# A change to a kernel

A Trainium2 kernel in Tile for eight cores. Each change is traced through the code before it is run; then its result is given, and at the end why.

## The inputs

From the reference program:

~~~python
kernel_name = 'mk_early_fusion_d1_tok_img1024_r4_6d58b0'
~~~

The reference program's inputs, by name, type and shape, before any split over the cores:

~~~text
x: bfloat16 [64, 3, 96, 96]
txt: bfloat16 [64, 32, 256]
L0_tok_W: bfloat16 [256, 768]
L0_tok_b: bfloat16 [256]
L0_tok_cls_token: bfloat16 [1, 1, 256]
L0_tok_pos_embedding: bfloat16 [1, 37, 256]
L0_attn_Wqkv: bfloat16 [256, 768]
L0_attn_bqkv: bfloat16 [768]
L0_attn_Wout: bfloat16 [256, 256]
L0_attn_bout: bfloat16 [256]
L0_ffn_wg: bfloat16 [256, 8]
L0_ffn_w1: bfloat16 [8, 256, 1024]
L0_ffn_b1: bfloat16 [8, 1024]
L0_ffn_w2: bfloat16 [8, 1024, 256]
L0_ffn_b2: bfloat16 [8, 256]
~~~

## The kernel

This version passes the check below. Lines that stand in the diff are not repeated here, as marked.

~~~python
import concourse.bass as bass
import concourse.tile as tile
from concourse import mybir
from concourse.libnrt import TRN2_NUM_CORES_PER_NODE, PhysicalAddress, get_dma_mask_from_physical, logical_to_physical_core_id
from concourse.masks import make_identity
from concourse.kernels.custom_comms.mesh import tile_mesh_allgather_device
F32 = mybir.dt.float32
BF = mybir.dt.bfloat16
U32 = mybir.dt.uint32
ALU = mybir.AluOpType
ACTF = mybir.ActivationFunctionType
AX = mybir.AxisListType
NT = 552
NTP = 640
E = 8
C = 192
CH = 96
CAP = 1104.0
GROUPS = [list(range(8))]
NP = [128, 128, 108, 108, 80]
def local_to_global():
    t = [[b * 69 + 37 + n for b in range(4 * i, 4 * i + 4) for n in range(32)] for i in range(2)]
    t += [[b * 69 + 1 + n for b in bs for n in range(36)] for bs in ((0, 1, 2), (3, 4, 5), (6, 7))]
    t[4] += [b * 69 for b in range(8)]
    return t
def input_shard_spec():
    s = (("core_a", "core_b", "hbm"), None, None)
    return {"x": s + (None,), "txt": s}
def kernel(tc, ins, outs):
    nc = tc.nc
    out = outs[0]
    x, txt = ins["x"], ins["txt"]
    pid = nc.vector.partition_id()
    nc.scalar.preload_act_table_set("natural_log_exp_and_others")
    with tc.sbuf_pool(name="const", bufs=1) as cp, tc.sbuf_pool(name="sb", bufs=1) as sb, \
            tc.tile_pool(name="dr", bufs=1, space=bass.MemoryType.DRAM) as dr, \
            tc.sbuf_pool(name="pP", bufs=2) as pPool:
        ea_cm = tc.sbuf_pool(name="ea", bufs=1)
        ea = ea_cm.__enter__()
        xs = [ea.tile([96, 768], BF, name=f"xs{c}") for c in range(3)]
# ... lines 41 to 61 stand in the diff
        nc.sync.dma_start(out=Wout[:], in_=ins["L0_attn_Wout"].rearrange("(c p) e -> p c e", p=128))
        wg = sb.tile([128, 2, 8], BF, name="wg")
        nc.sync.dma_start(out=wg[:], in_=ins["L0_ffn_wg"].rearrange("(c p) e -> p c e", p=128))
        b2 = sb.tile([8, 256], BF, name="b2")
        nc.sync.dma_start(out=b2[:], in_=ins["L0_ffn_b2"][:, :])
        w1 = [sb.tile([128, 2, 1024], BF, name=f"w1_{e}") for e in range(E)]
        w2 = [sb.tile([128, 8, 256], BF, name=f"w2_{e}") for e in range(E)]
        for e in range(E):
            nc.sync.dma_start(out=w1[e][:], in_=ins["L0_ffn_w1"][e].rearrange("(c p) h -> p c h", p=128))
# ... lines 71 to 79 stand in the diff
        eps = cp.tile([128, 1], F32, name="eps")
        nc.vector.memset(eps[:], 1e-5)
        S = ea.tile([39, 3, 128], BF, name="S")
        nc.gpsimd.memset(S[:], 0.0)
        def pick(ap, pattern, base):
            nc.gpsimd.affine_select(out=ap, in_=ap, pattern=pattern, compare_op=ALU.not_equal, fill=1.0, base=base,
                                    channel_multiplier=1)
        for j, nb in enumerate((3, 3, 2)):
            sv = S[:, j, 0:36 * nb].rearrange("k (b n) -> k b n", b=nb)
            pick(sv, [[0, nb], [-1, 36]], -1)
# ... lines 90 to 95 stand in the diff
            nc.gpsimd.iota(ap, pattern=pattern, base=base, channel_multiplier=0, allow_small_or_imprecise_dtypes=True)
        iota(origr[:, 0:2, :].rearrange("p t (b n) -> p (t b) n", b=4), [[69, 8], [1, 32]], 37)
        for j, nb in enumerate((3, 3, 2)):
            iota(origr[:, 2 + j, 0:36 * nb].rearrange("p (b n) -> p b n", b=nb), [[69, nb], [1, 36]], 1 + 207 * j)
# ... lines 100 to 117 stand in the diff
        iota8 = cp.tile([128, 8], F32, name="iota8")
        iota(iota8[:], [[1, 8]], 0)
        iotap = cp.tile([128, 2], F32, name="iotap")
        nc.gpsimd.iota(iotap[:], pattern=[[CH, 2]], base=0, channel_multiplier=1, allow_small_or_imprecise_dtypes=True)
        rmask = cp.tile([128, 8, 8], F32, name="rmask")
        nc.gpsimd.memset(rmask[:], 1.0)
        nc.gpsimd.affine_select(out=rmask[:], in_=rmask[:], pattern=[[1, 8], [-1, 8]], compare_op=ALU.is_gt,
# ... lines 125 to 137 stand in the diff
        VT = sb.tile([128, 2, 33], F32, name="VT")
        wgf = sb.tile([128, 2, 8], F32, name="wgf")
        xnT = ea.tile([128, 2, NTP], BF, name="xnT")
        hres = ea.tile([128, 5, 256], F32, name="hres")
        kvw = ea.tile([128, 5, 256], BF, name="kvw")
        kn = sb.tile([128, 5], F32, name="kn")
        selrk = sb.tile([128, 5, 8], BF, name="selrk")
        qb = ea.tile([128, 2, NTP], BF, name="qb")
        sqq = ea.tile([128, 2, NTP], BF, name="sqq")
        qk = ea.tile([128, 2, NTP], BF, name="qk")
        nc.vector.memset(qk[:, :, 256:NTP], 0.0)
        h2 = ea.tile([128, 5, 256], F32, name="h2")
        h2b = sb.tile([128, 5, 256], BF, name="h2b")
        h2T = ea.tile([128, 5, 2, 128], F32, name="h2T")
        tm = sb.tile([128, 5, 256], BF, name="tm")
        with tc.psum_pool(name="ps", bufs=8) as pp, tc.sbuf_pool(name="wk", bufs=3) as wk:
            def ps(shape, dt, nm):
                return pp.tile(shape, dt, name=nm, tag="ps")
            def rsqrt(out_, in_, bias=None):
                nc.scalar.activation(out=out_, in_=in_, func=ACTF.Ln, **({} if bias is None else {"bias": bias}))
                nc.scalar.activation(out=out_, in_=out_, func=ACTF.Exp, scale=-0.5)
            def stats(src):
                st = wk.tile([128, 6], F32, name="st")
                nc.vector.bn_stats(out=st[:], in_=src)
                mv = wk.tile([128, 2], F32, name="mv")
                nc.vector.bn_aggr(out=mv[:], in_=st[:])
# ... lines 164 to 197 stand in the diff
                        nc.tensor.matmul(qps[:], lhsT=Wqkv[:, c, m * 128:m * 128 + 128], rhs=xnT[:, c, t0:t1],
# ... lines 199 to 219 stand in the diff
                for s in range(2):
# ... lines 221 to 273 stand in the diff
            mv2 = sb.tile([128, 5, 2], F32, name="mv2")
            lg = sb.tile([128, 5, 8], F32, name="lg")
            nc.vector.tensor_copy(out=lg[:], in_=lps[:])
            mx = sb.tile([128, 5, 8], F32, name="mx")
            ix = sb.tile([128, 5, 8], U32, name="ix")
            for i in range(5):
                nc.vector.max(out=mx[:, i, :], in_=lg[:, i, :])
                nc.vector.max_index(out=ix[:, i, :], in_max=mx[:, i, :], in_values=lg[:, i, :])
            ixf = sb.tile([128, 5, 2], F32, name="ixf")
            nc.vector.tensor_copy(out=ixf[:], in_=ix[:, :, 0:2])
            M = sb.tile([128, 5, 2, 8], BF, name="M")
            for k in range(2):
                nc.vector.tensor_tensor(out=M[:, :, k, :], in0=iota8[:].unsqueeze(1).to_broadcast([128, 5, 8]),
                                        in1=ixf[:, :, k:k + 1].to_broadcast([128, 5, 8]), op=ALU.is_equal)
            Ms = sb.tile([128, 5, 8], BF, name="Ms")
            nc.vector.tensor_tensor(out=Ms[:], in0=M[:, :, 0], in1=M[:, :, 1], op=ALU.add)
            rps = ps([128, 5, 8], F32, "rps")
            for i in range(5):
# ... lines 292 to 298 stand in the diff
            nc.vector.tensor_tensor(out=sp[:], in0=rps[:], in1=big[:], op=ALU.add)
            def build_P(e):
                P = pPool.tile([128, 5, C], BF, name="P")
                for i in range(5):
                    nc.vector.tensor_scalar(out=P[:, i, :], in0=iotaC[:], scalar1=sp[:, i, e:e + 1], scalar2=None, op0=ALU.is_equal)
                return P
            for i in range(5):
                st = wk.tile([128, 6], F32, name="st")
                nc.vector.bn_stats(out=st[:], in_=h2[:, i])
                nc.vector.bn_aggr(out=mv2[:, i], in_=st[:])
            rsqrt(rs2[:], mv2[:, :, 1], eps[:])
            nm = sb.tile([128, 5], F32, name="nm")
            nc.vector.scalar_tensor_tensor(out=nm[:], in0=mv2[:, :, 0], scalar=-1.0, in1=rs2[:], op0=ALU.mult, op1=ALU.mult)
            for i in range(5):
# ... lines 313 to 339 stand in the diff
                                     start=False, stop=(i == 4), skip_group_check=True)
            rank = sb.tile([128, 6, 2, 8], F32, name="rank")
            nc.vector.tensor_copy(out=rank[:].rearrange("p i k e -> p i (k e)"), in_=kps[:])
            every = sb.tile([1, 8, 16], F32, name="every")
            mine = sb.tile([1, 16], F32, name="mine")
            nc.vector.tensor_copy(out=mine[:], in_=rank[0:1, 5].rearrange("p k e -> p (k e)"))
            tile_mesh_allgather_device(tc, every[:], mine[:], "R p f -> S p R f", replica_groups=GROUPS)
            mymask = cp.tile([128, 8], F32, name="mymask")
            nc.vector.tensor_copy(out=mymask[:], in_=rmask[:].rearrange("p q r -> p (q r)")[:, bass.ds(pid * 8, 8)])
            onesf = cp.tile([1, 128], F32, name="onesf")
            nc.vector.memset(onesf[:], 1.0)
            dl = sb.tile([128, 5, 8], F32, name="dl")
            nc.vector.tensor_tensor(out=dl[:], in0=mx[:], in1=mx[:, :, 0:1].to_broadcast([128, 5, 8]), op=ALU.subtract)
            nc.vector.tensor_tensor(out=dl[:], in0=dl[:], in1=rs2[:].unsqueeze(2).to_broadcast([128, 5, 8]), op=ALU.mult)
            ex = sb.tile([128, 5, 8], F32, name="ex")
            nc.scalar.activation(out=ex[:], in_=dl[:], func=ACTF.Exp)
            z = sb.tile([128, 5], F32, name="z")
            nc.vector.tensor_reduce(out=z[:], in_=ex[:], axis=AX.X, op=ALU.add)
            s2 = sb.tile([128, 5], F32, name="s2")
            nc.vector.tensor_reduce(out=s2[:], in_=ex[:, :, 0:2], axis=AX.X, op=ALU.add)
            nc.vector.scalar_tensor_tensor(out=s2[:], in0=z[:], scalar=1e-9, in1=s2[:], op0=ALU.mult, op1=ALU.max)
# ... lines 361 to 367 stand in the diff
            evm = sb.tile([128, 8, 16], F32, name="evm")
            nc.vector.tensor_tensor(out=evm[:], in0=ev[:], in1=mymask[:].unsqueeze(2).to_broadcast([128, 8, 16]), op=ALU.mult)
            base = sb.tile([128, 2, 8], F32, name="base")
            nc.vector.tensor_reduce(out=base[:].rearrange("p k e -> p (k e)"), in_=evm[:].rearrange("p r f -> p f r"), axis=AX.X, op=ALU.add)
            t1 = sb.tile([128, 8], F32, name="t1")
            nc.vector.tensor_reduce(out=t1[:], in_=ev[:, :, 0:8].rearrange("p r f -> p f r"), axis=AX.X, op=ALU.add)
            nc.vector.tensor_tensor(out=base[:, 1], in0=base[:, 1], in1=t1[:], op=ALU.add)
            gk = sb.tile([128, 5, 2, 8], F32, name="gk")
            for k in range(2):
                nc.vector.tensor_tensor(out=gk[:, :, k], in0=rank[:, 0:5, k],
                                        in1=base[:, k:k + 1].to_broadcast([128, 5, 8]), op=ALU.add)
                nc.vector.scalar_tensor_tensor(out=gk[:, :, k], in0=gk[:, :, k], scalar=CAP, in1=M[:, 0:5, k], op0=ALU.is_lt, op1=ALU.mult)
                nc.vector.tensor_tensor(out=gk[:, :, k], in0=gk[:, :, k],
                                        in1=gv[:, :, k:k + 1].to_broadcast([128, 5, 8]), op=ALU.mult)
# ... lines 382 to 437 stand in the diff
                                 skip_group_check=True)
                nc.vector.tensor_copy(out=ob[:, i, :], in_=acc[:, i, :])
            allo = fin.tile([128, 8, 1280], BF, name="allo")
            nc.gpsimd.memset(allo[:], 0.0)
            flat = ob[:].rearrange("p i d -> p (i d)")
            with tc.collective(replica_groups=GROUPS, shared_outs=[allo[:]], sems=8) as cc:
                for arm in tc.SwitchCoreId([mybir.EngineType.Pool], n=TRN2_NUM_CORES_PER_NODE):
                    r = arm.logical % 8
                    dst = logical_to_physical_core_id(arm.logical - r)
                    if r:
                        pa = PhysicalAddress.from_phys(dst)
                        cc.remote_dma(allo[:, r, :], flat, remote_sem=cc.sems[r], pid=pa.pnc, routing_id=pa.rid,
                                      dma_engine_mask=get_dma_mask_from_physical(arm.pa.phys, dst))
                    else:
                        cc.wait_entry_barrier(synchronizes=[allo[:]])
                        for s in range(1, 8):
                            m = get_dma_mask_from_physical(logical_to_physical_core_id(arm.logical + s), dst)
                            cc.wait_inc(cc.sems[s], bin(m).count("1"), acquire=[allo[:, s, :]])
            of = out.rearrange("b t d -> (b t) d")
            for r in range(8):
                eng = nc.sync if r % 2 == 0 else nc.scalar
                av = allo[:, r, :].rearrange("p (i d) -> p i d", i=5) if r else ob
                eng.dma_start(out=of[r * NT:r * NT + 512].rearrange("(i p) d -> p i d", p=128), in_=av[:, 0:4, :])
                eng.dma_start(out=of[r * NT + 512:r * NT + NT], in_=av[0:40, 4, :])
~~~

## The check

Each version is built for the chip and then run in the instruction-level simulator with its race detector on. The run must end, and the outputs must be finite and agree with the reference within bounds. A version can fail by a data race, a semaphore race, a deadlock, NaN or inf, wrong values, a read of memory that it has not written, or a refusal by the build. The simulator fills memory that was never written with NaN and refuses most reads of bytes that still belong to an earlier tile. Tile gives a tile its slot at its first write; tiles of one tag take their slots in the order in which the code first writes them, while other ready work may be reordered; a deadlock over slots is found when the kernel is built.

## Change 1, to the kernel above

~~~diff
--- before.py
+++ after.py
@@ -41,21 +41,21 @@
         for c, eng in enumerate((nc.sync, nc.scalar, nc.sync)):
             eng.dma_start(out=xs[c][:], in_=x[:, c].rearrange("b (r s) w -> b r (s w)", s=8))
         T = ea.tile([128, 2, 256], BF, name="T")
-        nc.scalar.dma_start(out=T[:], in_=txt.rearrange("(t b) n d -> (b n) t d", t=2))
         Wn = ea.tile([128, 2, 768], BF, name="Wn")
-        nc.sync.dma_start(out=Wn[:], in_=ins["L0_tok_W"].rearrange("(h p) d -> p h d", p=128))
+        nc.scalar.dma_start(out=Wn[:], in_=ins["L0_tok_W"].rearrange("(h p) d -> p h d", p=128))
+        nc.sync.dma_start(out=T[:], in_=txt.rearrange("(t b) n d -> (b n) t d", t=2))
+        V = ea.tile([39, 256], BF, name="V")
+        nc.scalar.dma_start(out=V[0:37], in_=ins["L0_tok_pos_embedding"][0])
+        nc.gpsimd.dma_start(out=V[37:38], in_=ins["L0_tok_cls_token"][0])
+        nc.gpsimd.dma_start(out=V[38:39], in_=ins["L0_tok_b"].rearrange("(o d) -> o d", o=1))
         Wqkv = ea.tile([128, 2, 768], BF, name="Wqkv")
-        nc.scalar.dma_start(out=Wqkv[:], in_=ins["L0_attn_Wqkv"].rearrange("(c p) e -> p c e", p=128))
+        nc.sync.dma_start(out=Wqkv[:], in_=ins["L0_attn_Wqkv"].rearrange("(c p) e -> p c e", p=128))
         bqkv = ins["L0_attn_bqkv"].rearrange("(o d) -> o d", o=1)
         bkv = ea.tile([1, 512], BF, name="bkv")
         nc.sync.dma_start(out=bkv[:], in_=bqkv[:, 256:768])
-        V = ea.tile([39, 256], BF, name="V")
-        nc.sync.dma_start(out=V[0:37], in_=ins["L0_tok_pos_embedding"][0])
-        nc.scalar.dma_start(out=V[37:38], in_=ins["L0_tok_cls_token"][0])
-        nc.sync.dma_start(out=V[38:39], in_=ins["L0_tok_b"].rearrange("(o d) -> o d", o=1))
         Vb = ea.tile([33, 256], BF, name="Vb")
+        nc.gpsimd.dma_start(out=Vb[32:33], in_=bqkv[:, 0:256])
         nc.sync.dma_start(out=Vb[0:32], in_=ins["L0_ffn_b1"].rearrange("e (j d) -> (e j) d", j=4))
-        nc.sync.dma_start(out=Vb[32:33], in_=bqkv[:, 0:256])
         boutB = ea.tile([128, 256], BF, name="boutB")
         nc.sync.dma_start(out=boutB[:], in_=ins["L0_attn_bout"][:].partition_broadcast(128))
         Wout = ea.tile([128, 2, 256], BF, name="Wout")
@@ -71,9 +71,7 @@
             nc.sync.dma_start(out=w2[e][:], in_=ins["L0_ffn_w2"][e].rearrange("(c p) d -> p c d", p=128))
         ident = cp.tile([128, 128], BF, name="ident")
         make_identity(nc, ident[:])
-        identf = cp.tile([128, 128], F32, name="identf")
-        nc.vector.tensor_copy(out=identf[:], in_=ident[:])
-        ones = cp.tile([128, 128], BF, name="ones")
+        ones = cp.tile([128, 512], BF, name="ones")
         nc.vector.memset(ones[:], 1.0)
         avgf = cp.tile([128, 128], F32, name="avgf")
         nc.vector.memset(avgf[:], 1.0 / 256)
@@ -90,6 +88,8 @@
             pick(sv, [[0, nb], [0, 36]], -38)
         pick(S[:, 2, 72:80], [[0, 8]], 0)
         pick(S[:, 2, 72:80], [[0, 8]], -37)
+        identf = cp.tile([128, 128], F32, name="identf")
+        nc.gpsimd.tensor_copy(out=identf[:], in_=ident[:])
         origr = ea.tile([128, 5, 128], F32, name="origr")
         nc.vector.memset(origr[:], 2000.0)
         def iota(ap, pattern, base):
@@ -100,18 +100,10 @@
         iota(origr[:, 4, 72:80], [[69, 8]], 0)
         otmp = ea.tile([128, 5, 128], F32, name="otmp")
         nc.gpsimd.tensor_tensor(out=otmp[:], in0=origr[:], in1=identf[:].unsqueeze(1).to_broadcast([128, 5, 128]), op=ALU.mult)
-        origc = cp.tile([128, 5], F32, name="origc")
-        nc.vector.tensor_reduce(out=origc[:], in_=otmp[:], axis=AX.X, op=ALU.add)
         iota69 = cp.tile([128, 8], F32, name="iota69")
         iota(iota69[:], [[69, 8]], 0)
-        sel = cp.tile([128, 5, 8], F32, name="sel")
-        sel2 = cp.tile([128, 5, 8], F32, name="sel2")
-        nc.vector.tensor_tensor(out=sel[:], in0=origc[:].unsqueeze(2).to_broadcast([128, 5, 8]),
-                                in1=iota69[:].unsqueeze(1).to_broadcast([128, 5, 8]), op=ALU.subtract)
-        nc.vector.tensor_scalar(out=sel2[:], in0=sel[:], scalar1=69.0, scalar2=None, op0=ALU.is_lt)
-        nc.vector.scalar_tensor_tensor(out=sel[:], in0=sel[:], scalar=0.0, in1=sel2[:], op0=ALU.is_ge, op1=ALU.mult)
         U = cp.tile([128, 128], BF, name="U")
-        nc.gpsimd.affine_select(out=U[:], in_=ones[:], pattern=[[1, 128]], compare_op=ALU.is_gt, fill=0.0,
+        nc.gpsimd.affine_select(out=U[:], in_=ones[:, 0:128], pattern=[[1, 128]], compare_op=ALU.is_gt, fill=0.0,
                                 base=0, channel_multiplier=-1)
         iotaC = cp.tile([128, C], BF, name="iotaC")
         iota(iotaC[:], [[1, C]], 0)
@@ -125,13 +117,22 @@
                                 fill=0.0, base=0, channel_multiplier=0)
         iotaN = ea.tile([128, NTP], F32, name="iotaN")
         iota(iotaN[:], [[1, NTP]], 0)
+        origc = cp.tile([128, 5], F32, name="origc")
         Perm = cp.tile([128, 5, NTP], BF, name="Perm")
-        L = ea.tile([128, 5, NTP], BF, name="L")
-        for i in range(5):
-            nc.gpsimd.tensor_scalar(out=Perm[:, i], in0=iotaN[:], scalar1=origc[:, i:i + 1], scalar2=None, op0=ALU.is_equal)
-        for i in range(5):
-            nc.gpsimd.tensor_scalar(out=L[:, i], in0=origr[:].rearrange("p j q -> p (j q)"), scalar1=origc[:, i:i + 1],
-                                    scalar2=None, op0=ALU.is_gt)
+        L = cp.tile([128, 5, NTP], BF, name="L")
+        sel = cp.tile([128, 5, 8], F32, name="sel")
+        sel2 = cp.tile([128, 5, 8], F32, name="sel2")
+        def order_consts():
+            nc.vector.tensor_reduce(out=origc[:], in_=otmp[:], axis=AX.X, op=ALU.add)
+            nc.vector.tensor_tensor(out=sel[:], in0=origc[:].unsqueeze(2).to_broadcast([128, 5, 8]),
+                                    in1=iota69[:].unsqueeze(1).to_broadcast([128, 5, 8]), op=ALU.subtract)
+            nc.vector.tensor_scalar(out=sel2[:], in0=sel[:], scalar1=69.0, scalar2=None, op0=ALU.is_lt)
+            nc.vector.scalar_tensor_tensor(out=sel[:], in0=sel[:], scalar=0.0, in1=sel2[:], op0=ALU.is_ge, op1=ALU.mult)
+            for i in range(5):
+                nc.gpsimd.tensor_scalar(out=Perm[:, i], in0=iotaN[:], scalar1=origc[:, i:i + 1], scalar2=None, op0=ALU.is_equal)
+            for i in range(5):
+                nc.gpsimd.tensor_scalar(out=L[:, i], in0=origr[:].rearrange("p j q -> p (j q)"), scalar1=origc[:, i:i + 1],
+                                        scalar2=None, op0=ALU.is_gt)
         xq = ea.tile([96, 3, 6, 8, 16], BF, name="xq")
         xT = ea.tile([128, 3, 2, 288], BF, name="xT")
         Wt = ea.tile([128, 6, 256], BF, name="Wt")
@@ -164,34 +165,35 @@
                 rs = wk.tile([128, 1], F32, name="rs")
                 rsqrt(rs[:], mv[:, 1:2], eps[:])
                 return mv, rs
-            kvT = ps([128, 2, 8], F32, "kvT")
-            qnp = ps([128, 5], F32, "qnp")
+            warm = ps([128, 512], F32, "warm")
+            for _ in range(7):
+                nc.tensor.matmul(warm[:], lhsT=ones[:, 0:128], rhs=ones[:], start=True, stop=True)
             def ln_tile(i, src):
                 mv, rs = stats(src)
                 xn = wk.tile([128, 256], BF, name="xn")
                 nc.vector.tensor_scalar(out=xn[:], in0=src, scalar1=mv[:, 0:1], scalar2=rs[:], op0=ALU.subtract, op1=ALU.mult)
+                return xn
+            def ln_transpose(i, xn):
                 tps = ps([128, 2, 128], BF, "tps")
                 for c in range(2):
                     nc.tensor.transpose(tps[:, c, :], xn[:, c * 128:c * 128 + 128], ident[:])
                 nc.scalar.copy(out=xnT[:, :, i * 128:i * 128 + 128], in_=tps[:])
+            def residual(i, src):
                 nc.vector.tensor_tensor(out=hres[:, i], in0=src, in1=boutB[:], op=ALU.add)
-            def kv_tile(i):
+            def kv_mm(i):
                 kvp = ps([128, 512], F32, "kvp")
-                nc.tensor.matmul(kvp[:], lhsT=ones[0:1, :], rhs=bkv[:], start=True, stop=False)
+                nc.tensor.matmul(kvp[:], lhsT=ones[0:1, 0:128], rhs=bkv[:], start=True, stop=False)
                 for c in range(2):
                     nc.tensor.matmul(kvp[:], lhsT=xnT[:, c, i * 128:i * 128 + 128], rhs=Wqkv[:, c, 256:768],
                                      start=False, stop=(c == 1))
-                junk = wk.tile([128, 256], BF, name="junk")
-                nc.scalar.activation(out=junk[:], in_=kvp[:, 0:256], func=ACTF.Square, accum_out=kn[:, i:i + 1])
                 ks = wk.tile([128, 256], BF, name="ks")
                 nc.scalar.copy(out=ks[:], in_=kvp[:, 0:256])
                 nc.vector.tensor_tensor(out=kvw[:, i], in0=ks[:], in1=kvp[:, 256:512], op=ALU.mult)
+                junk = wk.tile([128, 256], BF, name="junk")
+                nc.scalar.activation(out=junk[:], in_=kvp[:, 0:256], func=ACTF.Square, accum_out=kn[:, i:i + 1])
                 rsqrt(kn[:, i:i + 1], kn[:, i:i + 1])
                 nc.vector.tensor_scalar(out=selrk[:, i], in0=sel[:, i], scalar1=kn[:, i:i + 1], scalar2=None, op0=ALU.mult)
-                for c in range(2):
-                    nc.tensor.matmul(kvT[:, c, :], lhsT=kvw[0:NP[i], i, c * 128:c * 128 + 128], rhs=selrk[0:NP[i], i],
-                                     start=(i == 0 and c == 0), stop=(i == 4), skip_group_check=True)
-            def q_cols(t0, t1):
+            def q_mm(t0, t1):
                 for m in range(2):
                     qps = ps([128, t1 - t0], F32, "qps")
                     for c in range(2):
@@ -199,21 +201,9 @@
                                          start=(c == 0), stop=(c == 1))
                     nc.vector.tensor_scalar(out=qb[:, m, t0:t1], in0=qps[:], scalar1=VT[:, m, 32:33], scalar2=None, op0=ALU.add)
                     nc.scalar.activation(out=sqq[:, m, t0:t1], in_=qps[:], func=ACTF.Square, bias=VT[:, m, 32:33])
-                for i in range(t0 // 128, t1 // 128):
-                    for c in range(2):
-                        nc.tensor.matmul(qnp[:, i:i + 1], lhsT=sqq[:, c, i * 128:i * 128 + 128], rhs=ones[:, 0:1],
-                                         start=(i == 0 and c == 0), stop=(c == 1), skip_group_check=True)
-            for i in range(2):
-                ln_tile(i, T[:, i, :])
-            for c in range(3):
-                v = xs[c][:].rearrange("r (s w q) -> r w s q", s=8, w=6)
-                (nc.scalar.copy if c == 1 else nc.vector.tensor_copy)(out=xq[:, c], in_=v)
-            for c in range(2):
-                wps = ps([128, 6, 128], BF, "wps")
-                for q in range(6):
-                    nc.tensor.transpose(wps[:, q, :], Wn[:, c, q * 128:q * 128 + 128], ident[:])
-                nc.scalar.copy(out=Wt[:, :, c * 128:c * 128 + 128], in_=wps[:])
-            for c in range(3):
+            def permute(c, eng):
+                eng(out=xq[:, c], in_=xs[c][:].rearrange("r (s w q) -> r w s q", s=8, w=6))
+            def x_transpose(c):
                 xps = ps([128, 6, 96], BF, "xps")
                 for w in range(6):
                     nc.tensor.transpose(xps[:, w, :], xq[:, c, w].rearrange("r s q -> r (s q)"), ident[0:96, 0:96])
@@ -221,53 +211,101 @@
                     o = xT[:, c, s, :].rearrange("p (r w) -> p r w", w=6)
                     v = xps[:].rearrange("p w (r s) -> p s r w", s=2)[:, s]
                     (nc.vector.tensor_copy if s == 0 else nc.scalar.copy)(out=o, in_=v)
-            vps = ps([128, 2, 34], BF, "vps")
-            for c in range(2):
-                nc.tensor.transpose(vps[:, c, 0:33], Vb[:, c * 128:c * 128 + 128], ident[0:33, 0:33])
-            nc.vector.tensor_copy(out=VT[:], in_=vps[:, :, 0:33])
-            for j, n in enumerate((108, 108, 72)):
+            def w_transpose(c):
+                wps = ps([128, 6, 128], BF, "wps")
+                for q in range(6):
+                    nc.tensor.transpose(wps[:, q, :], Wn[:, c, q * 128:q * 128 + 128], ident[:])
+                nc.scalar.copy(out=Wt[:, 0:3, c * 128:c * 128 + 128], in_=wps[:, 0:3])
+                nc.vector.tensor_copy(out=Wt[:, 3:6, c * 128:c * 128 + 128], in_=wps[:, 3:6])
+            hsrc = {0: T[:, 0, :], 1: T[:, 1, :]}
+            def patches(j):
+                n = (108, 108, 72)[j]
                 hps = ps([128, 256], F32, "hps")
                 nc.tensor.matmul(hps[:], lhsT=S[:, j, :], rhs=V[:], start=True, stop=False, skip_group_check=True)
                 for q in range(6):
                     nc.tensor.matmul(hps[0:n], lhsT=xT[:, q // 2, q % 2, 108 * j:108 * j + n], rhs=Wt[:, q, :],
                                      start=False, stop=(q == 5), skip_group_check=True)
-                ln_tile(2 + j, hps[:])
-                if j == 0:
-                    for i in range(2):
-                        kv_tile(i)
-                    q_cols(0, 256)
-            nc.vector.tensor_copy(out=wgf[:], in_=wg[:])
-            gps = ps([128, 8], F32, "gps")
+                hsrc[2 + j] = hps[:]
+            permute(0, nc.vector.tensor_copy)
+            permute(1, nc.scalar.copy)
+            permute(2, nc.vector.tensor_copy)
+            x_transpose(0)
+            x_transpose(1)
+            x_transpose(2)
+            xn = {}
+            w_transpose(0)
+            w_transpose(1)
+            for i in range(2):
+                xn[i] = ln_tile(i, hsrc[i])
+            patches(0)
+            ln_transpose(0, xn[0])
+            ln_transpose(1, xn[1])
+            xn[2] = ln_tile(2, hsrc[2])
+            patches(1)
+            xn[3] = ln_tile(3, hsrc[3])
+            patches(2)
+            xn[4] = ln_tile(4, hsrc[4])
+            order_consts()
+            vps = ps([128, 2, 34], BF, "vps")
             for c in range(2):
-                nc.tensor.matmul(gps[:], lhsT=avgf[:], rhs=wgf[:, c], start=(c == 0), stop=(c == 1))
-            nc.vector.tensor_tensor(out=wgf[:], in0=wgf[:], in1=gps[:].unsqueeze(1).to_broadcast([128, 2, 8]), op=ALU.subtract)
-            for i in range(2, 5):
-                kv_tile(i)
-            q_cols(256, 640)
-            rq = sb.tile([128, 5], F32, name="rq")
-            rsqrt(rq[:], qnp[:])
+                nc.tensor.transpose(vps[:, c, 0:33], Vb[:, c * 128:c * 128 + 128], ident[0:33, 0:33])
+            nc.vector.tensor_copy(out=VT[:], in_=vps[:, :, 0:33])
+            kv_mm(0)
+            ln_transpose(2, xn[2])
+            residual(2, hsrc[2])
+            kv_mm(1)
+            ln_transpose(3, xn[3])
+            residual(3, hsrc[3])
+            kv_mm(2)
+            ln_transpose(4, xn[4])
+            residual(4, hsrc[4])
+            kv_mm(3)
+            kv_mm(4)
+            q_mm(0, 256)
+            q_mm(256, 640)
+            kvT = ps([128, 2, 8], F32, "kvT")
+            for c in range(2):
+                for i in range(5):
+                    nc.tensor.matmul(kvT[:, c, :], lhsT=kvw[0:NP[i], i, c * 128:c * 128 + 128], rhs=selrk[0:NP[i], i],
+                                     start=(i == 0 and c == 0), stop=(i == 4), skip_group_check=True)
+            qnp = ps([128, 5], F32, "qnp")
+            for i in range(5):
+                for c in range(2):
+                    nc.tensor.matmul(qnp[:, i:i + 1], lhsT=sqq[:, c, i * 128:i * 128 + 128], rhs=ones[:, 0:1],
+                                     start=(i == 0 and c == 0), stop=(c == 1), skip_group_check=True)
             kvs = sb.tile([128, 2, 8], BF, name="kvs")
             nc.vector.tensor_copy(out=kvs[:], in_=kvT[:])
             def times_kv(eng, c, t0, b0, nb, n):
                 f = lambda a: a[:, c, t0:t0 + nb * n].rearrange("p (b n) -> p b n", b=nb)
                 eng.tensor_tensor(out=f(qk), in0=f(qb), in1=kvs[:, c, b0:b0 + nb].unsqueeze(2).to_broadcast([128, nb, n]), op=ALU.mult)
             for c in range(2):
-                times_kv(nc.gpsimd, c, 256, 0, 3, 36)
                 times_kv(nc.vector, c, 0, 0, 8, 32)
+                times_kv(nc.gpsimd, c, 512, 6, 2, 36)
+                times_kv(nc.gpsimd, c, 584, 0, 8, 1)
             for c in range(2):
-                times_kv(nc.gpsimd, c, 384, 3, 3, 36)
-                times_kv(nc.vector, c, 512, 6, 2, 36)
-                times_kv(nc.vector, c, 584, 0, 8, 1)
-            lps = ps([128, 5, 8], F32, "lps")
+                times_kv(nc.vector, c, 256, 0, 3, 36)
+                times_kv(nc.vector, c, 384, 3, 3, 36)
+            rq = sb.tile([128, 5], F32, name="rq")
+            rsqrt(rq[:], qnp[:])
+            for i in range(2):
+                residual(i, hsrc[i])
+            nc.vector.tensor_copy(out=wgf[:], in_=wg[:])
+            gps = ps([128, 8], F32, "gps")
+            for c in range(2):
+                nc.tensor.matmul(gps[:], lhsT=avgf[:], rhs=wgf[:, c], start=(c == 0), stop=(c == 1))
+            nc.vector.tensor_tensor(out=wgf[:], in0=wgf[:], in1=gps[:].unsqueeze(1).to_broadcast([128, 2, 8]), op=ALU.subtract)
             for i in range(5):
                 ops_ = ps([128, 256], F32, "ops_")
                 for c in range(2):
                     nc.tensor.matmul(ops_[:], lhsT=qk[:, c, i * 128:i * 128 + 128], rhs=Wout[:, c, :], start=(c == 0), stop=(c == 1))
                 nc.vector.scalar_tensor_tensor(out=h2[:, i], in0=ops_[:], scalar=rq[:, i:i + 1], in1=hres[:, i], op0=ALU.mult, op1=ALU.add)
+            for i in range(5):
                 hps = ps([128, 2, 128], F32, "h2ps")
                 for c in range(2):
                     nc.tensor.transpose(hps[:, c, :], h2[:, i, c * 128:c * 128 + 128], identf[:])
                 nc.scalar.copy(out=h2T[:, i], in_=hps[:])
+            lps = ps([128, 5, 8], F32, "lps")
+            for i in range(5):
                 for c in range(2):
                     nc.tensor.matmul(lps[:, i, :], lhsT=h2T[:, i, c], rhs=wgf[:, c], start=(c == 0), stop=(c == 1))
             rs2 = sb.tile([128, 5], F32, name="rs2")
@@ -292,7 +330,7 @@
                 nc.tensor.matmul(rps[:, i, :], lhsT=U[:], rhs=Ms[:, i], start=(i == 0), stop=(i == 0), skip_group_check=True)
             for i in range(4):
                 for j in range(i + 1, 5):
-                    nc.tensor.matmul(rps[:, j, :], lhsT=ones[0:NP[i], :], rhs=Ms[0:NP[i], i], start=False, stop=(i == j - 1), skip_group_check=True)
+                    nc.tensor.matmul(rps[:, j, :], lhsT=ones[0:NP[i], 0:128], rhs=Ms[0:NP[i], i], start=False, stop=(i == j - 1), skip_group_check=True)
             big = sb.tile([128, 5, 8], F32, name="big")
             nc.vector.tensor_scalar(out=big[:], in0=Ms[:], scalar1=-1000.0, scalar2=1000.0, op0=ALU.mult, op1=ALU.add)
             sp = sb.tile([128, 5, 8], F32, name="sp")
@@ -313,27 +351,72 @@
                 nc.scalar.activation(out=tm[:, i], in_=h2[:, i], func=ACTF.Identity, scale=rs2[:, i:i + 1], bias=nm[:, i:i + 1])
                 nc.gpsimd.tensor_copy(out=h2b[:, i], in_=h2[:, i])
             Pe = {0: build_P(0)}
+            nc.scalar.preload_act_table_set("gelu_and_others")
+        ea_cm.__exit__(None, None, None)
+        with tc.psum_pool(name="ps2", bufs=1) as pp, tc.psum_pool(name="ps3", bufs=2) as pq, \
+                tc.sbuf_pool(name="ff", bufs=2) as ff, \
+                tc.sbuf_pool(name="fin", bufs=1) as fin:
+            acc = pp.tile([128, 6, 256], F32, name="acc")
+            def gather(e):
+                xps = pp.tile([128, 2, C], F32, name="xps")
+                for c in range(2):
+                    for i in range(5):
+                        nc.tensor.matmul(xps[:, c, :], lhsT=tm[0:NP[i], i, c * 128:c * 128 + 128], rhs=Pe[e][0:NP[i], i, :],
+                                         start=(i == 0), stop=(i == 4))
+                xg = ff.tile([128, 2, C], BF, name="xg")
+                nc.vector.tensor_copy(out=xg[:], in_=xps[:])
+                return xg
+            hTs = {}
+            def layer1(e, xg, part):
+                if part == 0:
+                    hTs[e] = ff.tile([128, 8, C], BF, name="hT")
+                for hc in range(4 * part, 4 * part + 4):
+                    hps = pq.tile([128, C], F32, name="hps")
+                    for c in range(2):
+                        nc.tensor.matmul(hps[:], lhsT=w1[e][:, c, hc * 128:hc * 128 + 128], rhs=xg[:, c, :],
+                                         start=(c == 0), stop=(c == 1))
+                    r = e * 4 + hc // 2
+                    nc.scalar.activation(out=hTs[e][:, hc, :], in_=hps[:], func=ACTF.Gelu, bias=VT[:, hc % 2, r:r + 1])
+            def layer2(e):
+                yps = pp.tile([CH, 2, 256], F32, name="yps")
+                for ch in range(2):
+                    for hc in range(8):
+                        nc.tensor.matmul(yps[:, ch, :], lhsT=hTs[e][:, hc, ch * CH:ch * CH + CH], rhs=w2[e][:, hc, :],
+                                         start=(hc == 0), stop=(hc == 7))
+                yb = ff.tile([CH, 2, 256], BF, name="yb")
+                nc.vector.tensor_copy(out=yb[:], in_=yps[:])
+                return yb
+            def combine(e, yb):
+                PT = ff.tile([CH, 2, NTP], BF, name="PT")
+                for ch in range(2):
+                    nc.vector.scalar_tensor_tensor(out=PT[:, ch, :], in0=spB[:, e, :], scalar=iotap[0:CH, ch:ch + 1],
+                                                   in1=gB[:, e, :], op0=ALU.is_equal, op1=ALU.mult)
+                for i in range(5):
+                    for ch in range(2):
+                        nc.tensor.matmul(acc[:, i, :], lhsT=PT[:, ch, i * 128:i * 128 + 128], rhs=yb[:, ch, :],
+                                         start=False, stop=False, skip_group_check=True)
             def row_bcast(src, nm):
                 sbf = sb.tile([128, 5, 8], BF, name=nm + "b")
                 nc.vector.tensor_copy(out=sbf[:], in_=src[:])
-                tps = [ps([8, 512], F32, nm + "ps0"), ps([8, 128], F32, nm + "ps1")]
                 rowT = sb.tile([8, NTP], BF, name=nm + "T")
-                for t, (a, b) in enumerate(((0, 512), (512, 640))):
+                for a, b in ((0, 320), (320, 640)):
+                    tps = pp.tile([8, 320], F32, name="misc", tag="misc")
                     for i in range(5):
-                        nc.tensor.matmul(tps[t][:], lhsT=sbf[0:NP[i], i], rhs=Perm[0:NP[i], i, a:b], start=(i == 0), stop=(i == 4))
-                    nc.scalar.copy(out=rowT[:, a:b], in_=tps[t][:])
+                        nc.tensor.matmul(tps[:], lhsT=sbf[0:NP[i], i], rhs=Perm[0:NP[i], i, a:b], start=(i == 0), stop=(i == 4))
+                    nc.vector.tensor_copy(out=rowT[:, a:b], in_=tps[:])
                 dd = dr.tile([8, NTP], BF, name=nm + "D")
-                nc.scalar.dma_start(out=dd[:], in_=rowT[:])
+                nc.sync.dma_start(out=dd[:], in_=rowT[:])
                 bb = sb.tile([CH, E, NTP], BF, name=nm + "B")
-                nc.scalar.dma_start(out=bb[:].rearrange("p e t -> p (e t)"),
-                                    in_=dd[:].rearrange("e t -> (e t)").partition_broadcast(CH))
+                for e0, e1 in ((0, 2), (2, 8)):
+                    nc.sync.dma_start(out=bb[:, e0:e1].rearrange("p e t -> p (e t)"),
+                                      in_=dd[e0:e1].rearrange("e t -> (e t)").partition_broadcast(CH))
                 return rowT, bb
-            _, spB = row_bcast(sp, "sp")
-            kps = ps([128, 6, 16], F32, "kps")
+            xg = gather(0)
+            kps = pp.tile([128, 6, 16], F32, name="misc", tag="misc")
             first = True
             Mf = M[:].rearrange("p i k e -> p i (k e)")
             for i in range(5):
-                nc.tensor.matmul(kps[:, 5, :], lhsT=ones[0:NP[i], :], rhs=Mf[0:NP[i], i], start=(i == 0), stop=(i == 4), skip_group_check=True)
+                nc.tensor.matmul(kps[:, 5, :], lhsT=ones[0:NP[i], 0:128], rhs=Mf[0:NP[i], i], start=(i == 0), stop=(i == 4), skip_group_check=True)
             for j in range(5):
                 for i in range(5):
                     nc.tensor.matmul(kps[:, j, :], lhsT=L[0:NP[i], i, j * 128:j * 128 + 128], rhs=Mf[0:NP[i], i],
@@ -361,7 +444,19 @@
             nc.vector.reciprocal(out=s2[:], in_=s2[:])
             gv = sb.tile([128, 5, 2], F32, name="gv")
             nc.vector.tensor_tensor(out=gv[:], in0=ex[:, :, 0:2], in1=s2[:].unsqueeze(2).to_broadcast([128, 5, 2]), op=ALU.mult)
-            evp = ps([128, 128], F32, "evp")
+            _, spB = row_bcast(sp, "sp")
+            layer1(0, xg, 0)
+            l2g = local_to_global()
+            for j in range(5):
+                hit = [i for i in range(5) if any(t // 128 == j for t in l2g[i])]
+                for n, i in enumerate(hit):
+                    nc.tensor.matmul(acc[:, j, :], lhsT=Perm[0:NP[i], i, j * 128:j * 128 + 128], rhs=h2b[0:NP[i], i],
+                                     start=(n == 0 and j % 2 == 0), stop=False, skip_group_check=True)
+            layer1(0, xg, 1)
+            Pe[1] = build_P(1)
+            xg = gather(1)
+            yb = layer2(0)
+            evp = pp.tile([128, 128], F32, name="misc", tag="misc")
             nc.tensor.matmul(evp[:], lhsT=onesf[:], rhs=every[:].rearrange("p r f -> p (r f)"), start=True, stop=True)
             ev = sb.tile([128, 8, 16], F32, name="ev")
             nc.vector.tensor_copy(out=ev[:].rearrange("p r f -> p (r f)"), in_=evp[:])
@@ -382,56 +477,15 @@
             g = sb.tile([128, 5, 8], F32, name="g")
             nc.vector.tensor_tensor(out=g[:], in0=gk[:, :, 0], in1=gk[:, :, 1], op=ALU.add)
             gT, gB = row_bcast(g, "g")
-        ea_cm.__exit__(None, None, None)
-        with tc.psum_pool(name="ps2", bufs=1) as pp, tc.psum_pool(name="ps3", bufs=2) as pq, \
-                tc.sbuf_pool(name="ff", bufs=2) as ff, \
-                tc.sbuf_pool(name="fin", bufs=1) as fin:
-            acc = pp.tile([128, 6, 256], F32, name="acc")
-            l2g = local_to_global()
-            for j in range(5):
-                hit = [i for i in range(5) if any(t // 128 == j for t in l2g[i])]
-                for n, i in enumerate(hit):
-                    nc.tensor.matmul(acc[:, j, :], lhsT=Perm[0:NP[i], i, j * 128:j * 128 + 128], rhs=h2b[0:NP[i], i],
-                                     start=(n == 0 and j % 2 == 0), stop=False, skip_group_check=True)
-            def gather(e):
-                xps = pp.tile([128, 2, C], F32, name="xps")
-                for c in range(2):
-                    for i in range(5):
-                        nc.tensor.matmul(xps[:, c, :], lhsT=tm[0:NP[i], i, c * 128:c * 128 + 128], rhs=Pe[e][0:NP[i], i, :],
-                                         start=(i == 0), stop=(i == 4))
-                xg = ff.tile([128, 2, C], BF, name="xg")
-                nc.vector.tensor_copy(out=xg[:], in_=xps[:])
-                return xg
-            xg = gather(0)
-            pend = None
-            for e in range(E):
+            for e in range(1, E):
+                layer1(e, xg, 0)
+                layer1(e, xg, 1)
+                combine(e - 1, yb)
                 if e + 1 < E:
                     Pe[e + 1] = build_P(e + 1)
-                nxt = gather(e + 1) if e + 1 < E else None
-                hT = ff.tile([128, 8, C], BF, name="hT")
-                for hc in range(8):
-                    hps = pq.tile([128, C], F32, name="hps")
-                    for c in range(2):
-                        nc.tensor.matmul(hps[:], lhsT=w1[e][:, c, hc * 128:hc * 128 + 128], rhs=xg[:, c, :],
-                                         start=(c == 0), stop=(c == 1))
-                    r = e * 4 + hc // 2
-                    nc.scalar.activation(out=hT[:, hc, :], in_=hps[:], func=ACTF.Gelu, bias=VT[:, hc % 2, r:r + 1])
-                yps = pp.tile([CH, 2, 256], F32, name="yps")
-                for ch in range(2):
-                    for hc in range(8):
-                        nc.tensor.matmul(yps[:, ch, :], lhsT=hT[:, hc, ch * CH:ch * CH + CH], rhs=w2[e][:, hc, :],
-                                         start=(hc == 0), stop=(hc == 7))
-                yb = ff.tile([CH, 2, 256], BF, name="yb")
-                nc.vector.tensor_copy(out=yb[:], in_=yps[:])
-                PT = ff.tile([CH, 2, NTP], BF, name="PT")
-                for ch in range(2):
-                    nc.vector.scalar_tensor_tensor(out=PT[:, ch, :], in0=spB[:, e, :], scalar=iotap[0:CH, ch:ch + 1],
-                                                   in1=gB[:, e, :], op0=ALU.is_equal, op1=ALU.mult)
-                for i in range(5):
-                    for ch in range(2):
-                        nc.tensor.matmul(acc[:, i, :], lhsT=PT[:, ch, i * 128:i * 128 + 128], rhs=yb[:, ch, :],
-                                         start=False, stop=False, skip_group_check=True)
-                xg = nxt
+                    xg = gather(e + 1)
+                yb = layer2(e)
+            combine(E - 1, yb)
             ob = fin.tile([128, 5, 256], BF, name="ob")
             for i in range(5):
                 nc.tensor.matmul(acc[:, i, :], lhsT=gT[:, i * 128:i * 128 + 128], rhs=b2[:], start=False, stop=True,
~~~

### Trace

1. The hunks, in diff order.
 - Loads: T, Wn, V, Wqkv and Vb change queue. Rows 37 and 38 of V and row 32 of Vb move to gpsimd.
 - `ones` becomes [128,512]. `identf` moves later, to gpsimd.
 - `origc`, `sel`, `Perm` and `L` are filled in `order_consts()`. `L` moves from `ea` to `cp`.
 - Front end: a `warm` PSUM tile; `ln_tile` is split; `kvT` and `qnp` are filled late; `times_kv` changes engines; the `lps` loop is split.
 - `preload_act_table_set("gelu_and_others")` is added and `ea` exits earlier. The rank, gate and broadcast work moves under pools `ps2`, `ps3`, `ff`, `fin`, with a new PSUM tag `misc`.
 - Expert loop: split into `layer1`, `layer2`, `combine`.

2. Loads. V[0:37], V[37:38] and V[38:39] cover all 39 rows that `S` (39 partitions) contracts with. Vb[0:32] and Vb[32:33] cover 33. The moved rows used sync or scalar into BF tiles before; the Trainium skill says a cast needs SWDGE, and gpsimd is SWDGE, so neither a plain copy nor a cast is refused there. Closed.

3. `ones` with 512 columns: does any `lhsT` still take all of them? kv uses `ones[0:1, 0:128]`, rps `ones[0:NP[i], 0:128]`, kps the same, U `ones[:, 0:128]`; qnp takes `ones[:, 0:1]` as rhs. `warm` uses lhsT 128 columns and rhs 512, giving 2048 B, one bank. All legal. `warm` is never read, so its NaN or value cannot spread.

4. `identf`: `nc.gpsimd.tensor_copy(out=identf[:], in_=ident[:])` precedes `otmp`, its first reader, and both operands are in SBUF. Closed.

5. `order_consts()`: who reads before it is called? `sel` is first read in `kv_mm(0)`, `Perm` in the acc and `row_bcast` matmuls, `L` in kps. The call stands before `vps` and `kv_mm(0)`. Its inputs `otmp`, `iota69`, `iotaN`, `origr` are written above, and `ea` is still open. Closed.

6. `xn` in `wk` (bufs=3) now has five tiles held across calls. Does xn3 lack a slot? Order: xn0, xn1, `patches(0)`, `ln_transpose(0)`, `ln_transpose(1)`, xn2, `patches(1)`, xn3, `patches(2)`, xn4. xn3 needs xn0, last read in `ln_transpose(0)`, already issued. xn4 needs xn1, likewise. Both transposes depend only on earlier work, so there is no cycle.

7. Tag "ps", 8 slots, numbered by first write: warm 1, xps 2-4, wps 5-6, hps(j=0) 7, tps0 8, tps1 9, hps(j=1) 10, hps(j=2) 11, vps 12, kvp0 13, tps2 14, kvp1 15, tps3 16, kvp2 17, tps4 18, kvp3 19, kvp4 20, qps 21-24, kvT 25, qnp 26, gps 27, ops_ 28-32, h2ps 33-37, lps 38, rps 39.
 The long-lived tiles are 7, 10, 11, each held until `residual`. Under rotation tile 15 needs 7, and `residual(2, hsrc[2])` comes before `kv_mm(1)`. Tile 18 needs 10, and `residual(3)` comes before `ln_transpose(4)`. Tile 19 needs 11, and `residual(4)` comes before `kv_mm(3)`. Tile 33 needs kvT, freed by the `kvs` copy; tile 34 needs qnp, freed by `rsqrt(rq...)`. Every releaser is earlier in code than its taker. No deadlock.

8. kvT flags: `start=(i == 0 and c == 0)` with c now outer. c=0,i=0 clears the bank's bits over all four quadrants; c=0 fills columns 0-7 through i=4. c=1,i=0 has start False on columns 8-15, whose bits are clear, so it overwrites, and i=1..4 add. By the Trainium skill's PSUM page one clear per bank with disjoint columns is the legal idiom. qnp likewise: i=0 clears, columns 1-4 overwrite then add. lps uses start per column group, each finished before the next; cleared bits leave data intact.

9. `wps` is read by scalar (0:3) and vector (3:6) in the same bank. Does this collide? Two engines in one bank × quadrant raise PSUM_COLLISION, the PSUM page says. Tile orders any two-engine pair in one bank of a tensor, reads included, so this closes.

10. `times_kv` covers 0-255, 256-363, 384-491, 512-583, 584-591, with batch offsets 0, 0, 3, 6, 0. gpsimd touches qk, qb and kvs only, all SBUF. The gaps come from the qk memset. `residual(0)` and `residual(1)` write hres before h2 reads it. VT is written before `q_mm`. Closed.

11. `ea` exit: which `ea` tiles are read afterwards? gather reads `tm` (sb) and P (pPool); kps reads `L` (cp), `M` (sb), `ones` (cp); row_bcast reads `Perm` (cp); acc reads `h2b` (sb); gates read `mx`, `rs2`, `rmask`, all sb or cp. h2, hres and origr are read only before. None remain.

12. PSUM in the second phase: acc 6144 B = 3 banks; xps 1536 B = 1; yps 2048 B = 1; misc, max 320×4 = 1280 B = 1; hps 768 B padded, two slots = 2. The total is 8 of 8, which fits. SBUF in this phase gains L 6400 B and ones 768 B, while ff (14848 B) and fin (about 23 KB) replace an `ea` that is larger; no limit is near.

13. `misc`, one slot: kps, sp halves (0,320) and (320,640), evp, g halves. kps is freed by the `rank` copy, each half by `rowT`, evp by the `ev` copy, each before the next first write in code. kps: `kps[:, 5]` starts with M=128, clearing the bank, and the other columns overwrite first. The sp tiles start at i=0 with M=8. Closed.

14. Broadcast: `bb[:, e0:e1]` for (0,2) and (2,8) covers e=0..7. `dd` is a tile of `dr`, so the read waits for the write's completion through Tile, not through queue order.

15. Expert schedule. e=0: gather(0), layer1 parts 0 and 1, P1, gather(1), layer2(0). Trip e=1: layer1(1) with xg1, combine(0), P2 takes P0's slot after gather(0), gather(2), layer2(1). Trip e=7: layer1(7) with xg7, combine(6), no gather, layer2(7); then combine(7). hT, xg, yb and PT have two slots each and no more than two are live. spB and gB are assigned before combine(0).

16. acc: is the residual seed still first? The Perm×h2b matmuls precede combine(0); j=0, 2, 4 start the three banks, j=1, 3 overwrite cleared bits; combine adds with start False; `gT`×`b2` comes last. The order holds on the in-order matmul stream.

17. Table sets: Exp follows the gelu preload. The Trainium skill says the back end places a load before every activation that needs one; the kernel already ran Gelu after preloading the ln/exp set. This costs time only.

18. Names: `ps` closes over `pp`, which is rebound, but `ps` is not called in the second phase: kps, evp and tps use `pp.tile`. The `pp` in gather is the new pool.

19. Weighing: no fault found. The riskiest new accesses are the PSUM tiles kept for `residual`, closed by `residual(2, hsrc[2])` standing before `kv_mm(1)`, and the reads after `ea`'s exit, closed by `L = cp.tile(...)`. The forecast is a pass, with residual doubt in the tight eight-bank budget and the unseen internals of the all-gather helper.

Verdict before the run: it passes the check (chance of passing: 83 in 100).

### Result

The version passed the check.

## Why change 1 passed

A near version read memory that it had not written, or went out of bounds:

~~~text
concourse.bass_interp.WorkerFailure: Worker process crashed during simulation: 1 (exit code 1), 2 (exit code 1), 3 (exit code 1), 4 (exit code 1), 5 (exit code 1), 6 (exit code 1), 7 (exit code 1), 8 (exit code 1)
Worker 1 raised RuntimeError: Attempt to read data for psum tensor hps_338 (id: 7) accessed memory that's partially uninitialized
(The other workers' errors are in this exception's `raised`, and on stderr.)
~~~

From that version to this one:

~~~diff
--- before.py
+++ after.py
@@ -222,8 +222,8 @@
                 n = (108, 108, 72)[j]
                 hps = ps([128, 256], F32, "hps")
+                nc.tensor.matmul(hps[:], lhsT=S[:, j, :], rhs=V[:], start=True, stop=False, skip_group_check=True)
                 for q in range(6):
                     nc.tensor.matmul(hps[0:n], lhsT=xT[:, q // 2, q % 2, 108 * j:108 * j + n], rhs=Wt[:, q, :],
-                                     start=(q == 0), stop=False, skip_group_check=True)
-                nc.tensor.matmul(hps[:], lhsT=S[:, j, :], rhs=V[:], start=False, stop=True, skip_group_check=True)
+                                     start=False, stop=(q == 5), skip_group_check=True)
                 hsrc[2 + j] = hps[:]
             permute(0, nc.vector.tensor_copy)
~~~

The place most easily broken is the order of the two kinds of matmul in `patches(j)`. `matmul(hps[:], lhsT=S[:, j, :], rhs=V[:], start=True, ...)` writes all 128 partitions and 256 columns first; the six patch matmuls then add into `hps[0:n]`, with n = 108, 108, 72.

The near version put the patch matmuls first, `start=(q == 0)` on `hps[0:n]`, and the full-height S matmul last with `start=False`. By the PSUM page a starting matmul clears bits over the quadrants it writes, and any write sets bits for whole quadrants. For n = 108 the write covers partitions 0-107, but its last quadrant is 96-127, so partitions 108-127 have their bits set and their data untouched. The S matmul would then add onto unwritten data there. For n = 72 the same holds for 72-95, while 96-127 lies outside the cleared region.

The message names a PSUM tensor `hps_338` read while partially uninitialized. It does not name the instruction, but the two versions differ only in these matmuls. The one that reads rows not yet written is the accumulating S matmul, since after it all 128 partitions are written. The PSUM page and the message agree: a full-height first write removes both cases. On the chip the near order would add stale PSUM contents (not run).

The trace in hindsight. The forecast was right, but the trace never examined the deciding place: it checked accumulate flags for `kvT`, `qnp`, `lps`, `kps` and `acc` (steps 8, 13, 16), not for `hps` in `patches`, where 128 partitions are started and only 108 or 72 accumulated.

Step 7, "Under rotation tile 15 needs 7", assumed an order of slot reuse that the printed lines do not fix.

Step 12, "fin (about 23 KB)", counts `allo` (20480 B) and `ob` (2560 B), 23040 B, which fits.

The pass settles the doubt about eight PSUM banks and the slot order, and the all-gather helper as far as the simulator checks it.

To carry over. Where matmuls of different partition heights accumulate in one PSUM tile, check that the starting one covers every partition that later ones add to or that is read, since trn2 sets the written bits per 32-partition quadrant.
